# A change to a kernel

A Trainium2 kernel in raw Bass. Each change is traced through the code before it is run; then its result is given, and at the end why.

## The inputs

From the reference program:

~~~python
kernel_name = 'mk_flamingo_gated_d1_seqx_r8_ab13e3'
~~~

The reference program's inputs, by name, type and shape:

~~~text
x: float32 [16, 64, 128]
ctx_1024: float32 [16, 64, 128]
g_xattn: float32 [1]
g_ffn: float32 [1]
L0_xattn_Wk: float32 [128, 128]
L0_xattn_Wv: float32 [128, 128]
L0_xattn_bv: float32 [128]
L0_xattn_Wq: float32 [128, 128]
L0_xattn_bq: float32 [128]
L0_xattn_Wo: float32 [128, 128]
L0_xattn_bo: float32 [128]
L0_ffn_gate_w: float32 [8, 128]
L0_ffn_w1: float32 [512, 8, 128]
L0_ffn_b1: float32 [8, 512]
L0_ffn_w2: float32 [128, 8, 512]
L0_ffn_b2: float32 [8, 128]
~~~

## The kernel

This version passes the check below. Parts that the changes do not touch are left out, as marked.

~~~python
from contextlib import ExitStack
import concourse.bass as bass
from concourse import mybir
ALU = mybir.AluOpType
ACT = mybir.ActivationFunctionType
AX_X = mybir.AxisListType.X
F32, F16, BF16 = mybir.dt.float32, mybir.dt.float16, mybir.dt.bfloat16
I32, U32 = mybir.dt.int32, mybir.dt.uint32
P = 128
BATCH, SEQ = 16, 64
TOKENS = BATCH * SEQ
TILES = TOKENS // P
SIZES = [2, 2, 2, 2]
GROUPS = len(SIZES)
STARTS = [sum(SIZES[:g]) for g in range(GROUPS + 1)]
PIECES = [(0, 2), (2, 4), (4, 8)]
PARTS = 8
EXPERTS, TOP_K, FF = 8, 2, 512
BLOCKS = FF // P
SLOTS = TOP_K * TOKENS
SLOT_TILE = P
EDGES = TOKENS // SLOT_TILE
REGION = TOKENS + SLOT_TILE
FIRST_ROW = SLOT_TILE
PAD_ROW = FIRST_ROW + EXPERTS * REGION
N_TILES = (SLOTS - EXPERTS) // SLOT_TILE + EXPERTS
FURTHER = N_TILES - EXPERTS
EARLY = 4
# ... lines 29 to 35 stand in the diff
ROW = P + 2
TARGET, GATE = P, P + 1
NO_TARGET = 4 * SLOTS
EPS = 1e-5
WSCALE = 16.0
# ... lines 41 to 47 stand in the diff
    QUERIES: [8.7, 10.5, 13.4, 18.2],
    COPY_QUERIES: [9.5, 11.3, 14.5, 19.3],
    SCORES: [10.0, 11.8, 15.8, 19.9],
    MAXIMUM: [11.3, 12.7, 16.6, 23.9],
    EXPONENT: [12.1, 13.8, 17.5, 24.6],
# ... lines 53 to 67 left out
    RANKS: [20.4, 23.1, 30.7, 35.5],
    FILL: [21.0, 24.6, 32.4, 36.7],
    SEND_A: [22.0, 27.1, 33.5, 38.5],
    SEND_B: [24.6, 29.7, 36.0, 41.1],
    W1_HIGH: [14.9, 20.6, 22.5, 26.3],
# ... lines 73 to 79 stand in the diff
HIGH_PARTS = 4
WQ, WK, WV, WOT, GATEW, BQ, BV, BO, GX, GF, B1 = 0, P, 2 * P, 3 * P, 4 * P, 4 * P + 8, 4 * P + 9, 4 * P + 10, 5 * P + 10, 5 * P + 11, 5 * P + 12
WCOLS = B1 + EXPERTS * BLOCKS
def gated_block(nc, x, ctx_t, wpack, b2, w1, w2, out):
    ctx = ExitStack()
    with ctx:
        def sb(name, shape, dt):
            return ctx.enter_context(nc.sbuf_tensor(name, shape, dt))
        def sem(name):
            return ctx.enter_context(nc.semaphore(name))
        rows_dram = nc.dram_tensor("dispatched", [PAD_ROW + SLOT_TILE, ROW], I32, kind="Internal").ap()
# ... lines 91 to 93 left out
        before = sb("before", [P, P], BF16)
# ... lines 95 to 97 left out
        region = sb("region", [1, EXPERTS], F32)
# ... lines 99 to 101 left out
        pad_from = sb("pad_from", [1, EXPERTS], I32)
# ... lines 103 to 105 left out
        lane = sb("lane", [P, 1], F32)
        token_i = sb("token_i", [P, TOKENS], I32)
# ... lines 108 to 110 left out
        tile_no = sb("tile_no", [P, FURTHER, EXPERTS], F32)
# ... lines 112 to 120 left out
        w1_sb = sb("w1_sb", [P, EXPERTS, FF], F32)
        w2_sb = sb("w2_sb", [P, EXPERTS, FF], F32)
        w1_hi = sb("w1_hi", [P, EXPERTS, FF], F16)
        w1_lo = sb("w1_lo", [P, EXPERTS, FF], F16)
# ... lines 125 to 157 left out
        index = sb("index", [P, TILES, EXPERTS], U32)
        choice = sb("choice", [P, TILES, TOP_K, EXPERTS], F32)
        chosen = sb("chosen", [P, TILES, EXPERTS], BF16)
# ... lines 161 to 164 left out
        place_k = sb("place_k", [P, TILES, TOP_K, EXPERTS], F32)
        slot = sb("slot", [P, TILES, TOP_K], U32)
        rows = sb("rows", [P, TILES, TOP_K, ROW], I32)
        counts = sb("counts", [P, EXPERTS], F32)
        over = sb("over", [P, EXPERTS, EDGES], F32)
        n_tiles = sb("n_tiles", [P, EXPERTS], F32)
        upto_n = sb("upto_n", [P, EXPERTS, EXPERTS], F32)
        ends = sb("ends", [P, EXPERTS], F32)
        past = sb("past", [P, FURTHER, EXPERTS], F32)
        past_n = sb("past_n", [P, FURTHER, EXPERTS], F32)
        tile_e = sb("tile_e", [P, FURTHER], F32)
        tile_base = sb("tile_base", [P, FURTHER], F32)
        tile_row = sb("tile_row", [P, FURTHER], F32)
        tile_row2 = sb("tile_row2", [P, FURTHER], F32)
        tile_rows = sb("tile_rows", [P, FURTHER], I32)
        tile_experts = sb("tile_experts", [P, FURTHER], I32)
        sel = sb("sel", [P, N_TILES], F16)
        pos = sb("pos", [P, TILES, EARLY], F32)
# ... lines 183 to 187 left out
        xs_t = sb("xs_t", [P, XS, 2, SLOT_TILE], F16)
        hid = sb("hid", [P, HIDS, BLOCKS, SLOT_TILE], F32)
        y_sb = sb("y_sb", [P, SCATTERED, P], F32)
        y_16 = sb("y_16", [P, LAST, 2, P], F16)
        last_i = sb("last_i", [P, LAST], I32)
        last_token = sb("last_token", [P, LAST], F32)
        whose = sb("whose", [P, LAST, TOKENS], F16)
        row_f, in_f = rows[:].bitcast(F32), in_rows[:].bitcast(F32)
        res = sb("res", [P, TILES, TOP_K, P], F32)
        out_sb = sb("out_sb", [P, TILES, P], F32)
        bank = [ctx.enter_context(nc.psum_tensor(f"bank{i}", [P, 512], F32)) for i in range(8)]
        once = bank[0]
        xnt_bank = bank[4]
        q_bank = bank[7]
        turn = [bank[1], bank[5]]
        probs_bank = [bank[2], bank[6]]
# ... lines 204 to 213 stand in the diff
        POOL_CHUNKS, DVE_CHUNKS = (1, 3), (0, 2)
        ld_x, ld_ctx, ld_w = [sem(f"ld_x{i}") for i in range(len(PIECES))], sem("ld_ctx"), sem("ld_w")
        ld_b, ld_w1, ld_w2 = sem("ld_b"), sem("ld_w1"), sem("ld_w2")
        pool_set, ident_ok, probs_zero, consts = sem("pool_set"), sem("ident_ok"), sem("probs_zero"), sem("consts")
        dve_set, ones_ok, pads_set, iotas, eps_added = sem("dve_set"), sem("ones_ok"), sem("pads_set"), sem("iotas"), sem("eps_added")
        zeroed = sem("zeroed")
        fused_ps, fused_ok, tanh_ok = sem("fused_ps"), sem("fused_ok"), sem("tanh_ok")
        bias_ok, xbias_ok, mean_set, region_set, numbers_set = sem("bias_ok"), sem("xbias_ok"), sem("mean_set"), sem("region_set"), sem("numbers_set")
# ... lines 222 to 231 left out
        placed = sem("placed")
        sent = sem("sent")
        high_ok, low_ok, hot_ok, first_ps, first_ok, first_out_ok, gated_ok = sem("high_ok"), sem("low_ok"), sem("hot_ok"), sem("first_ps"), sem("first_ok"), sem("first_out_ok"), sem("gated_ok")
        padded, pads_ok, filled = sem("padded"), sem("pads_ok"), sem("filled")
        count_ps, table_ok = sem("count_ps"), sem("table_ok")
        w1hi_ok, w1_ok, b2hi_ok, b2_ok = sem("w1hi_ok"), sem("w1_ok"), sem("b2hi_ok"), sem("b2_ok")
        loaded = [sem(f"loaded{t}") for t in range(N_TILES)]
        parts_ok, xs_in_ps, xs_ok, hid_in_ps, hid_ok = sem("parts_ok"), sem("xs_in_ps"), sem("xs_ok"), sem("hid_in_ps"), sem("hid_ok")
        y_in_ps, y_ok = sem("y_in_ps"), sem("y_ok")
        scattered = sem("scattered")
        zeros_set, cleared, tokens_set, y16_ok = sem("zeros_set"), sem("cleared"), sem("tokens_set"), sem("y16_ok")
        last_ps, whose_ok = [sem("last_ps0"), sem("last_ps1")], sem("whose_ok")
        ld_res, out_ok, pool_summed, pool_out_ok, stored = [sem(f"ld_res{i}") for i in range(len(chunks))], sem("out_ok"), sem("pool_summed"), sem("pool_out_ok"), sem("stored")
        x_view = x.rearrange("(t p) d -> p t d", p=P)
        out_view = out.rearrange("(t p) d -> p t d", p=P)
        res_view = results_dram.rearrange("(t p k) d -> p t k d", p=P, k=TOP_K)
        HALF = TILES // 2
        def experts_of(i, parts_of):
            return slice(i * EXPERTS // parts_of, (i + 1) * EXPERTS // parts_of)
        def group(g):
            return slice(STARTS[g], STARTS[g + 1])
# ... lines 253 to 260 left out
        def pad_experts(queue, a, b):
            at = nc.values_load_multi_w_load_instructions(
# ... lines 263 to 268 left out
        def _(sp):
# ... lines 270 to 275 left out
            sp.dma_start(w1_sb[:], w1).then_inc(ld_w1, 16)
            sp.dma_start(w2_sb[:], w2).then_inc(ld_w2, 16)
            sp.wait_ge(zeros_set, 1)
            sp.dma_start(results_dram.rearrange("(p j) d -> p j d", p=P), zeros[:, None, :].to_broadcast((P, SLOTS // P, P))).then_inc(cleared, 16)
            sp.wait_ge(pads_set, 1)
            sp.dma_start(rows_dram[PAD_ROW:PAD_ROW + SLOT_TILE, :], pad_rows[:]).then_inc(padded, 16)
            sp.wait_ge(pads_ok, 1)
# ... lines 283 to 287 left out
            for t in list(range(EARLY, EXPERTS)) + list(range(EARLY)):
                at = FIRST_ROW + t * REGION
                sp.dma_start(in_rows[:, t, :], rows_dram[at:at + SLOT_TILE, :]).then_inc(loaded[t], 16)
            sp.wait_ge(table_ok, 1)
            for u in range(FURTHER):
                if u % LOADS == 0:
                    first = table_values(sp, tile_rows, PAD_ROW, u)
                sp.dma_start(in_rows[:, EXPERTS + u, :], rows_dram[bass.ds(first[u % LOADS], SLOT_TILE), :]).then_inc(loaded[EXPERTS + u], 16)
# ... lines 296 to 302 stand in the diff
        def send(pool, g, t):
            pool.wait_ge(row_ok, g + 1)
            pool.wait_ge(rows_ok, t + 1)
            for k in range(TOP_K):
                pool.indirect_dma_start(rows_dram, bass.IndirectOffsetOnAxis(ap=slot[:, t, k:k + 1], axis=0),
                                        rows[:, t, k, :], None).then_inc(sent, 16)
        @block.gpsimd
        def _(pool):
# ... lines 311 to 313 left out
            pool.affine_select(out=ident[:], in_=ident[:], compare_op=ALU.not_equal, fill=1.0, base=0,
                               pattern=[[-1, P]], channel_multiplier=1).then_inc(ident_ok, 1)
            pool.iota(iota_i[:], [[1, EXPERTS]], base=0, channel_multiplier=0).then_inc(iotas, 1)
            pool.iota(region_i[:], [[REGION, EXPERTS]], base=FIRST_ROW, channel_multiplier=0).then_inc(iotas, 1)
            pool.iota(target[:], [[TOP_K * P, TILES], [1, TOP_K]], base=0, channel_multiplier=TOP_K).then_inc(iotas, 1)
            pool.iota(tile_i[:], [[1, FURTHER], [0, EXPERTS]], base=0, channel_multiplier=0).then_inc(iotas, 1)
            pool.iota(edge_i[:], [[0, EXPERTS], [SLOT_TILE, EDGES]], base=SLOT_TILE, channel_multiplier=0).then_inc(iotas, 1)
            pool.memset(probs[:], 0.0).then_inc(probs_zero, 1)
            pool.iota(lane_i[:], [[0, 1]], base=0, channel_multiplier=1).then_inc(iotas, 1)
            pool.iota(slot_i[:], [[1, SLOT_TILE]], base=0, channel_multiplier=0).then_inc(iotas, 1)
# ... lines 324 to 335 left out
            def root(to, with_eps, variance, power):
                nonlocal sums
                sums += 1
                pool.tensor_scalar(with_eps, variance, EPS, None, ALU.add).then_inc(eps_added, 1)
# ... lines 340 to 350 left out
            pool.tensor_copy(region_row[0:1, :, :], region_i[0:1, None, :].to_broadcast((1, max(SIZES), EXPERTS))).then_inc(region_set, 1)
            pool.tensor_copy(slot_no[:], slot_i[:]).then_inc(numbers_set, 1)
            pool.tensor_copy(rows[:, :, :, TARGET], target[:]).then_inc(numbers_set, 1)
# ... lines 354 to 356 left out
            for g in range(GROUPS):
                pool.tensor_tensor(x_bias[:, group(g), :], x_sb[:, group(g), :], out_bias[:, None, :].to_broadcast((P, SIZES[g], P)),
                                   ALU.add).then_inc(xbias_ok, 1)
            pool.tensor_copy(region[:], region_i[0:1, :]).then_inc(numbers_set, 1)
# ... lines 361 to 372 stand in the diff
                elif step == SEND_B:
                    send(pool, g, STARTS[g] + 1)
            limit = pool.to_reg(SLOTS - 1)
            pool.wait_ge(cleared, 16)
            for t in range(SCATTERED):
                if t < EARLY:
                    pool.wait_ge(gated_ok, t + 1)
                else:
                    pool.wait_ge(y_ok, t - EARLY + 1)
# ... lines 382 to 387 stand in the diff
                pool.tensor_tensor(out_sb[:, q, :], res[:, q, 0, :], x1[:, q, :], ALU.add).then_inc(pool_summed, 1)
                pool.wait_ge(pool_summed, i + 1)
                pool.tensor_tensor(out_sb[:, q, :], out_sb[:, q, :], res[:, q, 1, :], ALU.add).then_inc(pool_out_ok, 1)
        @block.scalar
        def _(act):
# ... lines 393 to 398 left out
            act.activation(fused[:, 0:P], once[:, 0:P], ACT.Copy)
            act.wait_ge(tanh_ok, 1)
            act.activation(fused[:, P:2 * P], once[:, P:2 * P], ACT.Copy, scale=tanhs[:, 0:1])
            act.activation(fused[:, 2 * P:], once[:, 2 * P:3 * P + 1 + EXPERTS], ACT.Copy).then_inc(fused_ok, 1)
            def copy_values(g):
                act.wait_ge(v_ps, g + 1)
                act.activation(v_sb[:, group(g), 0:P], turn[g % 2][:, 0:SIZES[g] * P].rearrange("p (t d) -> p t d", d=P),
                               ACT.Copy).then_inc(v_ok, 1)
            def copy_nt(g):
                act.wait_ge(xnt_ps, g + 1)
                act.activation(xn_t[:, tokens(g)], xnt_bank[:, 0:SIZES[g] * P], ACT.Copy).then_inc(xnt_ok, 1)
# ... lines 410 to 413 left out
            def exp_scores(g):
# ... lines 415 to 417 left out
                for h in range(2):
                    half = slice(h * SEQ, (h + 1) * SEQ)
                    act.activation(probs[half, group(g), half], s_sub[half, group(g), :], ACT.Exp,
                                   scale=SCORE_SCALE).then_inc(prob_ok, 1)
# ... lines 422 to 438 left out
            def root_near(g):
                act.wait_ge(eps_set, 1)
                act.wait_ge(var2_ok, g + 1)
                act.activation(log_var[:, group(g)], meanvar2[:, group(g), 1], ACT.Ln, bias=eps[:, 0:1]).then_inc(log_ok, 1)
                act.wait_ge(log_ok, g + 1)
                act.activation(near[:, group(g)], log_var[:, group(g)], ACT.Exp, scale=-0.5).then_inc(near_ok, 1)
            def weights_hi(to, at, loaded_all, made, i):
                act.wait_ge(loaded_all, 16)
                q = experts_of(i, HIGH_PARTS)
                act.activation(to[:, q], at[:, q], ACT.Copy, scale=WSCALE).then_inc(made, 1)
            def rows_high(g):
                act.wait_ge(rows_ok, STARTS[g + 1])
                act.activation(rows_16[:, group(g), 0, :], row_f[:, group(g), 0, 0:P], ACT.Copy).then_inc(high_ok, 1)
            def bias_high():
                act.wait_ge(ld_b, 32)
                act.wait_ge(pool_set, 6)
                act.activation(b2_16[0:2 * LANES, :], b2_in[:], ACT.Copy, scale=WSCALE).then_inc(b2hi_ok, 1)
            def copy_first(t):
                act.wait_ge(first_ps, t + 1)
                act.activation(xs_first[:, t, :, :], gather_ps[t % 2][:, 0:2 * P].rearrange("p (c s) -> p c s", c=2), ACT.Copy).then_inc(first_ok, 1)
# ... lines 459 to 464 stand in the diff
                elif step == COPY_NORM_T:
                    copy_nt(g)
                elif step == COPY_QUERIES:
                    copy_q(g)
                elif step == EXPONENT:
                    exp_scores(g)
# ... lines 471 to 476 stand in the diff
                elif step == EXP_LOGITS:
                    exp_logits(g)
                elif step == ROOT:
                    root_near(g)
                elif step == HIGH:
# ... lines 482 to 488 stand in the diff
            for t in range(N_TILES):
                if t < EARLY:
# ... lines 491 to 507 stand in the diff
                for _ in range(times):
                    pe.matmul(to, ones[:], ones[:, None, :].to_broadcast((P, 4, P)), start=True, stop=True)
            pe.wait_ge(ones_ok, 1)
            keep_clock(turn[0][:, :], CLOCK_START)
# ... lines 512 to 520 left out
            def values(g):
# ... lines 522 to 526 left out
                for j in range(SIZES[g]):
                    t = STARTS[g] + j
                    mm = pe.matmul(turn[g % 2][:, j * P:(j + 1) * P], ctx_sb[:, t * P:(t + 1) * P], fused[:, P:2 * P],
                                   start=True, stop=True)
                mm.then_inc(v_ps, 1)
            def norm_t(g):
# ... lines 533 to 535 left out
                for j in range(SIZES[g]):
                    mm = pe.transpose(xnt_bank[:, j * P:(j + 1) * P], xn[:, STARTS[g] + j, :], ident[:])
# ... lines 538 to 546 left out
            def scores(g):
# ... lines 548 to 552 left out
                for j in range(SIZES[g]):
                    for h in range(2):
                        at = (STARTS[g] + j) * P + h * SEQ
                        mm = pe.matmul(score[g % 2][h * SEQ:(h + 1) * SEQ, j * SEQ:(j + 1) * SEQ],
# ... lines 557 to 559 left out
            def probs_t(g):
# ... lines 561 to 563 left out
                for j in range(SIZES[g]):
                    mm = pe.transpose(probs_bank[g % 2][:, j * P:(j + 1) * P], probs[:, STARTS[g] + j, :], ident[:])
                mm.then_inc(pt_ps, 1)
            def attend(g):
# ... lines 568 to 571 left out
                for j in range(SIZES[g]):
                    mm = pe.matmul(score[g % 2][:, j * (P + 1):(j + 1) * (P + 1)], p_t[:, (STARTS[g] + j) * P:(STARTS[g] + j + 1) * P],
                                   v_sb[:, STARTS[g] + j, :], start=True, stop=True)
                mm.then_inc(o_ps, 1)
            def x1_turn(g):
                pe.wait_ge(x1_ok, STARTS[g + 1])
                for j in range(SIZES[g]):
                    mm = pe.transpose(turn[g % 2][:, j * P:(j + 1) * P], x1[:, STARTS[g] + j, :], ident[:])
                mm.then_inc(x1t_ps, 1)
            def route(g):
                pe.wait_ge(x1t_ok, g + 1)
                for j in range(SIZES[g]):
                    at = LOGIT + j * EXPERTS
                    mm = pe.matmul(turn[g % 2][:, at:at + EXPERTS], x1_t[:, (STARTS[g] + j) * P:(STARTS[g] + j + 1) * P],
                                   fused[:, 3 * P + 1:], start=True, stop=True)
                mm.then_inc(logit_ps, 1)
            def ranks(g):
# ... lines 589 to 595 left out
                def counted(u, j):
                    return chosen[:, u, None, :].to_broadcast((P, n - j, EXPERTS))
                pe.matmul(into(0), before[:], chosen[:, group(g), :], start=True, stop=False)
                mm = pe.matmul(into(0), ones[:], region_row[:, 0:n, :], start=False, stop=n == 1 and g == 0)
                for u in range(STARTS[g]):
                    mm = pe.matmul(into(0), ones[:], counted(u, 0), start=False, stop=n == 1 and u == STARTS[g] - 1)
                for j in range(1, n):
                    mm = pe.matmul(into(j), ones[:], counted(STARTS[g] + j - 1, j), start=False, stop=j == n - 1)
                mm.then_inc(rank_ps, 1)
            def gather(e):
# ... lines 606 to 616 stand in the diff
                mm.then_inc(first_ps, 1)
            def count():
                for t in range(TILES):
                    mm = pe.matmul(count_bank[:, COUNT:COUNT + EXPERTS], ones[:], chosen[:, t, :],
                                   start=t == 0, stop=t == TILES - 1)
                mm.then_inc(count_ps, 1)
            pe.wait_ge(ident_ok, 1)
            for step, g in ORDER:
                if step == VALUES:
                    values(g)
                elif step == NORM_T:
                    norm_t(g)
                elif step == QUERIES:
                    queries(g)
                elif step == SCORES:
# ... lines 632 to 640 left out
                elif step == RANKS:
                    ranks(g)
                    if g == GROUPS - 1:
                        count()
            def turn_rows(t):
                pe.wait_ge(parts_ok, t - EARLY + 1)
                to = xs_ps[t % 2][:, :].bitcast(F16)
                for c in range(2):
                    mm = pe.transpose(to[:, c * P:(c + 1) * P], parts[:, t % XS, c, :], ident16[:])
                mm.then_inc(xs_in_ps, 1)
            def hidden(t, e):
                if t < EARLY:
                    pe.wait_ge(first_ok, t + 1)
                    hi, lo = xs_first[:, t, 0, :], xs_first[:, t, 1, :]
                else:
                    pe.wait_ge(xs_ok, t - EARLY + 1)
# ... lines 657 to 724 stand in the diff
            def then(instruction):
                nonlocal done
                instruction.then_inc(dve, 1)
                done += 1
                return done
            v.memset(b2_in[:], 0.0).then_inc(zeroed, 1)
            v.memset(ones[:], 1.0).then_inc(ones_ok, 1)
            then(v.memset(region_row[:], 0.0))
# ... lines 733 to 735 left out
            v.tensor_scalar(mean_out[:], ident[:], 1.0 / P, None, ALU.subtract).then_inc(mean_set, 1)
            v.wait_ge(ld_w, 16)
            v.tensor_copy(out_bias[:], wp[:, BV:BV + 1].to_broadcast((P, P))).then_inc(dve_set, 1)
            def normalise(i):
                v.wait_ge(rstd_ok, i + 1)
                for t in range(*PIECES[i]):
                    v.tensor_scalar(xn[:, t, :], x_sb[:, t, :], meanvar[:, t, 0:1], rstd[:, t:t + 1],
                                    ALU.subtract, ALU.mult).then_inc(xn_ok, 1)
            for i, (a, b) in enumerate(PIECES):
                tiles = range(a, b)
                v.wait_ge(ld_x[i], 16)
                for t in tiles:
                    n = then(v.bn_stats(stats[:, t, :], x_sb[:, t, :]))
# ... lines 749 to 755 left out
            n = then(v.tensor_tensor(out_bias[:], fused[:, 2 * P + 1:3 * P + 1], wp[:, BO:BO + P], ALU.add))
            v.wait_ge(dve, n)
            v.wait_ge(tanh_ok, 1)
            v.tensor_scalar(out_bias[:], out_bias[:], tanhs[:, 0:1], None, ALU.mult).then_inc(bias_ok, 1)
            normalise(len(PIECES) - 1)
            def bias_low():
                v.wait_ge(b2hi_ok, 1)
# ... lines 763 to 776 stand in the diff
                v.wait_ge(high_ok, g + 1)
                v.tensor_tensor(rows_16[:, group(g), 1, :], row_f[:, group(g), 0, 0:P], rows_16[:, group(g), 0, :], ALU.subtract).then_inc(low_ok, 1)
            def score_max(g):
                s = score[g % 2][:, 0:SIZES[g] * SEQ].rearrange("p (j s) -> p j s", j=SIZES[g])
                v.wait_ge(s_ps, g + 1)
                n = then(v.tensor_reduce(s_max[:, group(g)], s, AX_X, ALU.max))
                v.wait_ge(dve, n)
                v.tensor_tensor(s_sub[:, group(g), :], s, s_max[:, group(g), None].to_broadcast((P, SIZES[g], SEQ)),
                                ALU.subtract).then_inc(sub_ok, 1)
            def residual(g):
# ... lines 787 to 789 left out
                n = then(v.reciprocal(rden[:, group(g)], attended[:, :, P]))
                v.wait_ge(dve, n)
                for j in range(SIZES[g]):
                    t = STARTS[g] + j
                    v.scalar_tensor_tensor(x1[:, t, :], attended[:, j, 0:P], rden[:, t:t + 1],
                                           x_bias[:, t, :], ALU.mult, ALU.add).then_inc(x1_ok, 1)
            def statistics(g):
                v.wait_ge(x1_ok, STARTS[g + 1])
# ... lines 798 to 805 left out
            def choose(g):
                def logits(t):
                    at = LOGIT + (t - STARTS[g]) * EXPERTS
# ... lines 809 to 821 left out
                v.tensor_tensor(chosen[:, group(g), :], choice[:, group(g), 0, :], choice[:, group(g), 1, :],
                                ALU.add).then_inc(chosen_ok, 1)
            def negated_means(g):
# ... lines 825 to 827 left out
                n = then(v.tensor_tensor(newton[:, group(g)], near_square[:, group(g)], half_var[:, group(g)], ALU.mult))
                v.wait_ge(dve, n)
                v.scalar_tensor_tensor(rstd2[:, group(g)], newton[:, group(g)], 1.5, near[:, group(g)], ALU.add, ALU.mult).then_inc(rstd2_ok, 1)
                v.wait_ge(rstd2_ok, g + 1)
                v.scalar_tensor_tensor(nbias[:, group(g)], meanvar2[:, group(g), 0], -1.0, rstd2[:, group(g)],
                                       ALU.mult, ALU.mult).then_inc(nbias_ok, 1)
            def gates(g):
                v.wait_ge(exps_ok, g + 1)
                n = then(v.tensor_reduce(exp_sum[:, group(g)], exps[:, group(g), :], AX_X, ALU.add))
                v.wait_ge(dve, n)
                n = then(v.reciprocal(exp_rec[:, group(g)], exp_sum[:, group(g)]))
                v.wait_ge(dve, n)
                then(v.scalar_tensor_tensor(row_f[:, group(g), :, GATE], exps[:, group(g), 0:TOP_K], tanhs[:, 1:2],
                                            exp_rec[:, group(g), None].to_broadcast((P, SIZES[g], TOP_K)), ALU.mult, ALU.mult))
# ... lines 842 to 861 stand in the diff
                    gates(g)
                    places(g)
                    slots(g)
            def weights_lo(to, at, hi, hi_made, made_lo, i):
                q = experts_of(i, PARTS)
# ... lines 867 to 875 stand in the diff
                elif step == STATS:
                    statistics(g)
                elif step == CHOOSE:
                    choose(g)
                elif step == NBIAS:
                    negated_means(g)
                elif step == W1_LOW:
                    weights_lo(w1_lo, w1_sb, w1_hi, w1hi_ok, w1_ok, g)
                elif step == FILL:
# ... lines 885 to 897 stand in the diff
            v.wait_ge(dve, n)
# ... lines 899 to 926 stand in the diff
                    v.wait_ge(xs_in_ps, t - EARLY - XS + 1)
                n = then(v.tensor_copy(parts[:, t % XS, 0, :], in_f[:, t, 0:P]))
                v.wait_ge(dve, n)
                v.tensor_tensor(parts[:, t % XS, 1, :], in_f[:, t, 0:P], parts[:, t % XS, 0, :], ALU.subtract).then_inc(parts_ok, 1)
# ... lines 931 to 942 stand in the diff
                if t < SCATTERED:
# ... lines 944 to 951 stand in the diff
                then(v.tensor_copy(token_no[:], token_i[:]))
                for t in range(SCATTERED, N_TILES):
                    v.wait_ge(loaded[t], 16)
                n = then(v.tensor_scalar(last_i[:], in_rows[:, SCATTERED:N_TILES, TARGET], 1, None, ALU.logical_shift_right))
                v.wait_ge(dve, n)
                n = then(v.tensor_copy(last_token[:], last_i[:]))
                v.wait_ge(dve, n)
            def one_hot(i):
                v.tensor_scalar(whose[:, i, :], token_no[:], last_token[:, i:i + 1], None, ALU.is_equal).then_inc(whose_ok, 1)
            def base_sum(c):
                q = chunks[c]
                v.wait_ge(ld_res[c], 16)
# ... lines 964 to 994 stand in the diff
                    v.wait_ge(pool_out_ok, POOL_CHUNKS.index(i) + 1)
                else:
                    v.wait_ge(dve, summed[DVE_CHUNKS.index(i)])
                v.tensor_tensor(out_sb[:, q, :], out_sb[:, q, :], sum_ps[i // 2][:, (i % 2) * 2 * P:(i % 2 + 1) * 2 * P].rearrange(
                    "p (t d) -> p t d", d=P), ALU.add).then_inc(out_ok, 1)
# ... lines 1000 to 1025 left out
~~~

## The check

Each version is built for the chip and then run in the instruction-level simulator with its race detector on. The run must end, and the outputs must be finite and agree with the reference within bounds. A version can fail by a data race, a semaphore race, a deadlock, NaN or inf, wrong values, a read of memory that it has not written, or a refusal by the build. The simulator fills memory that was never written with NaN and refuses most reads of bytes that still belong to an earlier tile. The race detector takes semaphore waits and drains, with what follows from them, as order. Queue order serves between TensorE's matmuls and transposes, except in the row-tile case below; on another engine it does not order a compute instruction's write after an earlier compute instruction's read, whatever the distance. It also counts as data races, when nothing orders them, two engines on one PSUM bank and 32-partition quadrant, reads included; two matmuls from different row tiles of one tiling mode into one bank and quadrant; and two Pool instructions in which different Q7 cores both read or both write the same 16 partitions, the cores being counted from each operand's start partition. A wait on an engine's compute instruction covers its earlier compute instructions. Most reads of SBUF or PSUM bytes last written under another tensor's name are refused, padding included.

## Change 1, to the kernel above

~~~diff
--- before.py
+++ after.py
@@ -29,7 +29,7 @@
 CLOCK_START = 9
 LOADS = 4
 LANES = 32
-HID_PS, HIDS, XS = 3, 3, 3
+HALVES, HIDS, XS = 2, 3, 3
 LAG = 2
 LAST, ONE_HOTS = 5, 10
 SCATTERED = N_TILES - LAST
@@ -41,7 +41,7 @@
 SCORE_SCALE = float(P) ** -0.5
 (NORM_T, COPY_NORM_T, QUERIES, COPY_QUERIES, SCORES, MAXIMUM, EXPONENT, PROBS_T, COPY_PROBS_T, VALUES,
  COPY_VALUES, ATTEND, RESIDUAL, X1_T, COPY_X1_T, STATS, ROOT, NBIAS, ROWS, ROUTE, CHOOSE, EXP_LOGITS,
- RANKS, FILL, SEND_A, SEND_B, W1_HIGH, W1_LOW, NUMBERS, HIGH, LOW) = range(31)
+ RANKS, FILL, SEND_A, SEND_B, W1_HIGH, W1_LOW, HIGH, LOW) = range(30)
 TIMES = {
     NORM_T: [7.5, 9.4, 11.2, 15.2],
     COPY_NORM_T: [8.1, 9.9, 11.8, 16.3],
@@ -73,7 +73,6 @@
     W1_LOW: [27.3],
     HIGH: [26.2, 30.8, 30.85, 34.5],
     LOW: [27.25, 34.3],
-    NUMBERS: [22.0],
 }
 ORDER = [(step, g) for _, step, g in sorted((TIMES[step][g], step, g) for step in TIMES for g in range(len(TIMES[step])))]
 W1_LOW_EARLY = 1
@@ -204,10 +203,10 @@
         score = [bank[3], bank[0]]
         LOGIT = max(SIZES) * P
         RANK, COUNT = LOGIT + max(SIZES) * EXPERTS, 0
-        gather_ps = [bank[4], bank[7]]
+        gather_ps = [bank[4], bank[0]]
         count_bank = bank[2]
         xs_ps = [bank[0], bank[4]]
-        hid_ps = [bank[1], bank[5], bank[3]]
+        hid_ps = [bank[1], bank[5], bank[3], bank[7]]
         y_ps = [bank[2], bank[6]]
         sum_ps = [bank[0], bank[4]]
         chunks = [slice(2 * i, 2 * i + 2) for i in range(4)]
@@ -296,7 +295,7 @@
             sp.wait_ge(scattered, 16 * SCATTERED)
             for i, q in enumerate(chunks):
                 sp.dma_start(res[:, q, :, :], res_view[:, q, :, :]).then_inc(ld_res[i], 16)
-            for i, q in enumerate(chunks):
+            for i, q in list(enumerate(chunks))[0::2]:
                 sp.wait_ge(out_ok, i + 1)
                 sp.dma_start(out_view[:, q, :], out_sb[:, q, :]).then_inc(stored, 16)
             sp.wait_ge(stored, 16 * len(chunks))
@@ -361,12 +360,11 @@
             pool.tensor_scalar(lane_at[:], lane_i[:], LANES - 0.5, -float(LANES), ALU.is_gt, ALU.mult).then_inc(numbers_set, 1)
             pool.tensor_copy(tile_no[:], tile_i[:]).then_inc(numbers_set, 1)
             pool.tensor_copy(edge[:], edge_i[:]).then_inc(numbers_set, 1)
+            pool.wait_ge(numbers_set, 6)
             pool.memset(zeros[:], 0.0).then_inc(zeros_set, 1)
-            pool.iota(token_i[:], [[1, TOKENS]], base=0, channel_multiplier=0).then_inc(tokens_set, 1)
             pool.memset(pad_rows[:], 0).then_inc(pool_set, 1)
             pool.wait_ge(pool_set, 10)
             pool.memset(pad_rows[:, TARGET:TARGET + 1], NO_TARGET).then_inc(pads_set, 1)
-            pool.wait_ge(numbers_set, 6)
             for step, g in ORDER:
                 if step == SEND_A:
                     send(pool, g, STARTS[g])
@@ -382,6 +380,8 @@
                 pool.indirect_dma_start(results_dram, bass.IndirectOffsetOnAxis(ap=in_rows[:].bitcast(U32)[:, t, TARGET:TARGET + 1], axis=0),
                                         y_sb[:, t, :], None, bounds_check=limit,
                                         oob_is_err=False).then_inc(scattered, 16)
+                if t == 1:
+                    pool.iota(token_i[:], [[1, TOKENS]], base=0, channel_multiplier=0).then_inc(tokens_set, 1)
             for i, c in enumerate(POOL_CHUNKS):
                 q = chunks[c]
                 pool.wait_ge(ld_res[c], 16)
@@ -459,6 +459,10 @@
             def first_out(t):
                 act.wait_ge(y_in_ps, t + 1)
                 act.activation(y_sb[:, t, :], y_ps[t % 2][:, 0:P], ACT.Copy).then_inc(first_out_ok, 1)
+            def first_gated(t):
+                act.wait_ge(loaded[t], 16)
+                act.wait_ge(first_out_ok, t + 1)
+                act.activation(y_sb[:, t, :], y_sb[:, t, :], ACT.Copy, scale=in_f[:, t, GATE:GATE + 1]).then_inc(gated_ok, 1)
             for step, g in ORDER:
                 if step == COPY_VALUES:
                     copy_values(g)
@@ -471,6 +475,8 @@
                 elif step == COPY_PROBS_T:
                     copy_pt(g)
                 elif step == ROWS:
+                    if g == GROUPS - 1:
+                        bias_high()
                     fill_rows(g)
                 elif step == COPY_X1_T:
                     copy_x1t(g)
@@ -482,7 +488,6 @@
                     rows_high(g)
                 elif step == W1_HIGH:
                     weights_hi(w1_hi, w1_sb, ld_w1, w1hi_ok, g)
-            bias_high()
             act.activation(gelu_first[:], tanhs[:], ACT.Gelu_apprx_tanh)
             experts = [slice(e, e + 1) for e in range(EXPERTS)]
             b1 = wp[:, B1:B1 + EXPERTS * BLOCKS].rearrange("p (e b) -> p e b", b=BLOCKS)
@@ -491,17 +496,25 @@
                     copy_first(t)
                 if t >= HIDS:
                     act.wait_ge(y_in_ps, t - HIDS + 1)
-                act.wait_ge(hid_in_ps, t + 1)
                 for b in range(BLOCKS):
-                    mm = act.activation(hid[:, t % HIDS, b, :], hid_ps[t % HID_PS][:, b * P:(b + 1) * P], ACT.Gelu_apprx_tanh,
+                    h = HALVES * t + b // HALVES
+                    if b % HALVES == 0:
+                        act.wait_ge(hid_in_ps, h + 1)
+                    mm = act.activation(hid[:, t % HIDS, b, :], hid_ps[h % len(hid_ps)][:, (b % HALVES) * P:(b % HALVES + 1) * P], ACT.Gelu_apprx_tanh,
                                         bias=b1[:, experts[t], b:b + 1], scale=1.0 / WSCALE)
-                mm.then_inc(hid_ok, 1)
-                if 1 <= t <= EARLY:
-                    first_out(t - 1)
+                    if b % HALVES == HALVES - 1:
+                        mm.then_inc(hid_ok, 1)
+                if 2 <= t < EARLY + 2:
+                    first_out(t - 2)
                 if t == EARLY:
                     act.wait_ge(table_ok, 1)
                 if EARLY <= t < EARLY + FURTHER / LOADS:
                     experts += [bass.ds(e, 1) for e in table_values(act, tile_experts, EXPERTS - 1, (t - EARLY) * LOADS)]
+                if EARLY + 1 <= t < 2 * EARLY + 1:
+                    first_gated(t - EARLY - 1)
+            for i, q in list(enumerate(chunks))[1::2]:
+                act.wait_ge(out_ok, i + 1)
+                act.dma_start(out_view[:, q, :], out_sb[:, q, :]).then_inc(stored, 16)
         @block.tensor
         def _(pe):
             def keep_clock(to, times):
@@ -606,11 +619,12 @@
                 if e == 0:
                     pe.wait_ge(xnt_ok, GROUPS)
                     pe.wait_ge(q_ok, GROUPS)
-                    pe.wait_ge(low_ok, GROUPS)
                 if e >= 2:
                     pe.wait_ge(first_ok, e - 1)
                 for t in range(TILES):
                     pe.wait_ge(hot_ok, e * TILES + t + 1)
+                    if e == 0 and t in STARTS:
+                        pe.wait_ge(low_ok, STARTS.index(t) + 1)
                     for c in range(2):
                         mm = pe.matmul(gather_ps[e % 2][:, c * P:(c + 1) * P], rows_16[:, t, c, :], hot[:, e, t, :],
                                        start=t == 0 and c == 0, stop=t == TILES - 1 and c == 1)
@@ -657,68 +671,69 @@
                     hi, lo = xs_t[:, t % XS, 0, :], xs_t[:, t % XS, 1, :]
                 if t < EXPERTS:
                     pe.wait_ge(w1_ok, t + 1)
-                if HID_PS <= t < LAG + HID_PS - 1:
-                    pe.wait_ge(hid_ok, t - HID_PS + 1)
                 for b in range(BLOCKS):
-                    to = hid_ps[t % HID_PS][:, b * P:(b + 1) * P]
+                    h = HALVES * t + b // HALVES
+                    to = hid_ps[h % len(hid_ps)][:, (b % HALVES) * P:(b % HALVES + 1) * P]
                     f = slice(b * P, (b + 1) * P)
                     pe.matmul(to, w1_hi[:, e, f], hi, start=True, stop=False)
                     pe.matmul(to, w1_hi[:, e, f], lo, start=False, stop=False)
                     mm = pe.matmul(to, w1_lo[:, e, f], hi, start=False, stop=True)
-                mm.then_inc(hid_in_ps, 1)
+                    if b % HALVES == HALVES - 1:
+                        mm.then_inc(hid_in_ps, 1)
             def output(t, e):
                 if 2 <= t < EARLY + 2:
                     pe.wait_ge(first_out_ok, t - 1)
                 if t >= EARLY + 2:
                     pe.wait_ge(y_ok, min(t - 1, SCATTERED) - EARLY)
                 if t - 2 >= SCATTERED:
-                    pe.wait_ge(y16_ok, t - 1 - SCATTERED)
+                    pe.wait_ge(y16_ok, 2 * (t - 1 - SCATTERED))
                 to = y_ps[t % 2][:, 0:P]
                 pe.matmul(to, sel[:, t:t + 1].to_broadcast((P, P)), b2_16[:], start=True, stop=False)
-                pe.wait_ge(hid_ok, t + 1)
                 for b in range(BLOCKS):
+                    if b % HALVES == 0:
+                        pe.wait_ge(hid_ok, HALVES * t + b // HALVES + 1)
                     mm = pe.matmul(to, hid[:, t % HIDS, b, :], w2_sb[:, e, b * P:(b + 1) * P], start=False, stop=b == BLOCKS - 1)
                 mm.then_inc(y_in_ps, 1)
             def sum_last(t):
                 i = t - SCATTERED
-                pe.wait_ge(y16_ok, i + 1)
                 if i == 0:
                     pe.wait_ge(whose_ok, LAST)
                     pe.wait_ge(xs_ok, N_TILES - EARLY)
-                for h in range(2):
-                    for j in range(HALF):
-                        to = sum_ps[h][:, j * P:(j + 1) * P]
-                        at = whose[:, i, (h * HALF + j) * P:(h * HALF + j + 1) * P]
-                        pe.matmul(to, at, y_16[:, i, 0, :], start=i == 0 and j == 0, stop=False)
-                        mm = pe.matmul(to, at, y_16[:, i, 1, :], start=False, stop=i == LAST - 1 and j == HALF - 1)
-                    if i == LAST - 1:
-                        mm.then_inc(last_ps[h], 1)
+                for c in range(2):
+                    pe.wait_ge(y16_ok, 2 * i + c + 1)
+                    for h in range(2):
+                        for j in range(HALF):
+                            to = sum_ps[h][:, j * P:(j + 1) * P]
+                            at = whose[:, i, (h * HALF + j) * P:(h * HALF + j + 1) * P]
+                            mm = pe.matmul(to, at, y_16[:, i, c, :], start=i == 0 and j == 0 and c == 0, stop=i == LAST - 1 and j == HALF - 1 and c == 1)
+                        if i == LAST - 1 and c == 1:
+                            mm.then_inc(last_ps[h], 1)
             experts = [slice(e, e + 1) for e in range(EXPERTS)]
             for t in range(EARLY):
                 gather(t)
-                if t == 1:
+                if t == 2:
                     pe.wait_ge(ld_w2, 16)
                     pe.wait_ge(b2_ok, 1)
                     pe.wait_ge(pads_ok, 1)
-                if t >= 1:
-                    output(t - 1, experts[t - 1])
+                if t >= 2:
+                    output(t - 2, experts[t - 2])
                 hidden(t, experts[t])
+            output(EARLY - 2, experts[EARLY - 2])
             for t in range(EARLY, EARLY + LAG):
                 turn_rows(t)
-            output(EARLY - 1, experts[EARLY - 1])
-            for t in range(EARLY, N_TILES + LAG + 1):
+            for t in range(EARLY, N_TILES + 2):
                 if t < N_TILES:
                     hidden(t, experts[t])
-                if t + LAG < N_TILES:
-                    turn_rows(t + LAG)
                 if t == EARLY:
                     pe.wait_ge(table_ok, 1)
                 if EARLY <= t < EARLY + FURTHER / LOADS:
                     experts += [bass.ds(e, 1) for e in table_values(pe, tile_experts, EXPERTS - 1, (t - EARLY) * LOADS)]
-                if EARLY + LAG <= t < N_TILES + LAG:
-                    output(t - LAG, experts[t - LAG])
-                if t - LAG - 1 >= SCATTERED:
-                    sum_last(t - LAG - 1)
+                if t <= N_TILES:
+                    output(t - 1, experts[t - 1])
+                if t + LAG < N_TILES:
+                    turn_rows(t + LAG)
+                if t - 2 >= SCATTERED:
+                    sum_last(t - 2)
         @block.vector
         def _(v):
             done = 0
@@ -763,14 +778,14 @@
                 low = slice(LANES, 2 * LANES)
                 v.scalar_tensor_tensor(b2_16[low, :], b2_in[low, :], WSCALE, b2_16[low, :], ALU.mult, ALU.subtract).then_inc(b2_ok, 1)
             def lanes():
-                v.wait_ge(numbers_set, 6)
                 n = then(v.tensor_tensor(lane[:, 0:1], lane_at[:], lane_i[:], ALU.add))
                 v.wait_ge(dve, n)
                 then(v.tensor_scalar(sel[:, 0:EXPERTS], tile_no[:, 0:EXPERTS, 0], lane[:, 0:1], 1.0 / WSCALE, ALU.is_equal, ALU.mult))
             pos_made = {}
-            def one_hots(e):
+            v.wait_ge(numbers_set, 6)
+            def one_hots(e, a=0, b=TILES):
                 v.wait_ge(dve, pos_made[GROUPS - 1])
-                for t in range(TILES):
+                for t in range(a, b):
                     v.tensor_scalar(hot[:, e, t, :], slot_no[:], float(FIRST_ROW + e * REGION), pos[:, t, e:e + 1],
                                     ALU.add, ALU.is_equal).then_inc(hot_ok, 1)
             def rows_low(g):
@@ -842,20 +857,30 @@
             def places(g):
                 v.wait_ge(rank_ps, g + 1)
                 ranked = turn[g % 2][:, RANK:RANK + SIZES[g] * EXPERTS].rearrange("p (j e) -> p j e", j=SIZES[g])
+                pos_made[g] = then(v.tensor_tensor(pos[:, group(g), :], chosen[:, group(g), 0:EARLY], ranked[:, :, 0:EARLY], ALU.mult))
                 v.tensor_tensor(place_k[:, group(g), :, :], choice[:, group(g), :, :],
                                 ranked[:, :, None, :].to_broadcast((P, SIZES[g], TOP_K, EXPERTS)), ALU.mult).then_inc(placed, 1)
-                if g == GROUPS - 1:
-                    rows_low(GROUPS - 2)
+            def slots(g):
                 v.wait_ge(placed, g + 1)
-                pos_made[g] = then(v.tensor_tensor(pos[:, group(g), :], place_k[:, group(g), 0, 0:EARLY], place_k[:, group(g), 1, 0:EARLY], ALU.add))
-            def slots(g):
                 with nc.allow_low_precision(reason="a sum of one row number below 2 ** 24 and zeros, taken in FP32 and stored as an integer"):
                     v.tensor_reduce(slot[:, group(g), :], place_k[:, group(g), :, :], AX_X, ALU.add).then_inc(row_ok, 1)
+            counts_made = []
+            def counted():
+                v.wait_ge(count_ps, 1)
+                counts_made.append(then(v.tensor_copy(counts[:], count_bank[:, COUNT:COUNT + EXPERTS])))
+            def pads():
+                v.wait_ge(dve, counts_made[0])
+                v.tensor_tensor(pad_from[:], counts[0:1, :], region[:], ALU.add).then_inc(pads_ok, 1)
             def fill_rows_of(g):
                 if g == GROUPS - 1:
                     places(g)
-                    rows_low(g)
-                    one_hots(0)
+                    counted()
+                    one_hots(0, 0, STARTS[2])
+                    pads()
+                    rows_low(2)
+                    one_hots(0, STARTS[2], STARTS[3])
+                    rows_low(3)
+                    one_hots(0, STARTS[3])
                     gates(g)
                     slots(g)
                 else:
@@ -867,9 +892,7 @@
                 v.wait_ge(hi_made, i * HIGH_PARTS // PARTS + 1)
                 v.scalar_tensor_tensor(to[:, q, :], at[:, q, :], WSCALE, hi[:, q, :], ALU.mult, ALU.subtract).then_inc(made_lo, 1)
             for step, g in ORDER:
-                if step == NUMBERS:
-                    lanes()
-                elif step == MAXIMUM:
+                if step == MAXIMUM:
                     score_max(g)
                 elif step == RESIDUAL:
                     residual(g)
@@ -885,13 +908,16 @@
                     fill_rows_of(g)
                 elif step == LOW:
                     rows_low(g)
-            v.wait_ge(count_ps, 1)
-            n = then(v.tensor_copy(counts[:], count_bank[:, COUNT:COUNT + EXPERTS]))
-            v.wait_ge(dve, n)
-            v.tensor_tensor(pad_from[:], counts[0:1, :], region[:], ALU.add).then_inc(pads_ok, 1)
+            lanes()
+            def low_weights(i):
+                weights_lo(w1_lo, w1_sb, w1_hi, w1hi_ok, w1_ok, i)
             one_hots(1)
+            low_weights(1)
             bias_low()
-            weights_lo(w1_lo, w1_sb, w1_hi, w1hi_ok, w1_ok, 1)
+            one_hots(2)
+            low_weights(2)
+            one_hots(3)
+            low_weights(3)
             n = then(v.tensor_tensor(over[:], counts[:, :, None].to_broadcast((P, EXPERTS, EDGES)), edge[:], ALU.is_gt))
             v.wait_ge(dve, n)
             n = then(v.tensor_reduce(n_tiles[:], over[:], AX_X, ALU.add))
@@ -899,28 +925,25 @@
             n = then(v.tensor_tensor(upto_n[:], upto[:], n_tiles[:, None, :].to_broadcast((P, EXPERTS, EXPERTS)), ALU.mult))
             v.wait_ge(dve, n)
             n = then(v.tensor_reduce(ends[:], upto_n[:], AX_X, ALU.add))
-            v.wait_ge(dve, n)
-            one_hots(2)
-            weights_lo(w1_lo, w1_sb, w1_hi, w1hi_ok, w1_ok, 2)
-            n = then(v.tensor_tensor(past[:], tile_no[:], ends[:, None, :].to_broadcast((P, FURTHER, EXPERTS)), ALU.is_ge))
-            v.wait_ge(dve, n)
-            then(v.tensor_reduce(tile_e[:], past[:], AX_X, ALU.add))
-            n = then(v.tensor_tensor(past_n[:], past[:], n_tiles[:, None, :].to_broadcast((P, FURTHER, EXPERTS)), ALU.mult))
-            v.wait_ge(dve, n)
-            n = then(v.tensor_reduce(tile_base[:], past_n[:], AX_X, ALU.add))
-            v.wait_ge(dve, n)
-            for e in range(3, EARLY):
-                one_hots(e)
-                weights_lo(w1_lo, w1_sb, w1_hi, w1hi_ok, w1_ok, e)
-            then(v.tensor_scalar(sel[:, EXPERTS:], tile_e[:], lane[:, 0:1], 1.0 / WSCALE, ALU.is_equal, ALU.mult))
-            then(v.tensor_scalar(tile_experts[:], tile_e[:], float(EXPERTS - 1), None, ALU.min))
-            n = then(v.tensor_tensor(tile_row[:], tile_no[:, :, 0], tile_base[:], ALU.subtract))
-            v.wait_ge(dve, n)
-            n = then(v.tensor_scalar(tile_row2[:], tile_e[:], float(REGION // SLOT_TILE), FIRST_ROW / SLOT_TILE + 1.0, ALU.mult, ALU.add))
-            v.wait_ge(dve, n)
-            n = then(v.tensor_tensor(tile_base[:], tile_row[:], tile_row2[:], ALU.add))
-            v.wait_ge(dve, n)
-            v.tensor_scalar(tile_rows[:], tile_base[:], float(SLOT_TILE), float(PAD_ROW), ALU.mult, ALU.min).then_inc(table_ok, 1)
+            low_weights(4)
+            def table_bases():
+                v.wait_ge(dve, n)
+                m = then(v.tensor_tensor(past[:], tile_no[:], ends[:, None, :].to_broadcast((P, FURTHER, EXPERTS)), ALU.is_ge))
+                v.wait_ge(dve, m)
+                then(v.tensor_reduce(tile_e[:], past[:], AX_X, ALU.add))
+                m = then(v.tensor_tensor(past_n[:], past[:], n_tiles[:, None, :].to_broadcast((P, FURTHER, EXPERTS)), ALU.mult))
+                v.wait_ge(dve, m)
+                return then(v.tensor_reduce(tile_base[:], past_n[:], AX_X, ALU.add))
+            def table_rows(bases):
+                v.wait_ge(dve, bases)
+                m = then(v.tensor_tensor(tile_row[:], tile_no[:, :, 0], tile_base[:], ALU.subtract))
+                then(v.tensor_scalar(sel[:, EXPERTS:], tile_e[:], lane[:, 0:1], 1.0 / WSCALE, ALU.is_equal, ALU.mult))
+                then(v.tensor_scalar(tile_experts[:], tile_e[:], float(EXPERTS - 1), None, ALU.min))
+                m = then(v.tensor_scalar(tile_row2[:], tile_e[:], float(REGION // SLOT_TILE), FIRST_ROW / SLOT_TILE + 1.0, ALU.mult, ALU.add))
+                v.wait_ge(dve, m)
+                m = then(v.tensor_tensor(tile_base[:], tile_row[:], tile_row2[:], ALU.add))
+                v.wait_ge(dve, m)
+                v.tensor_scalar(tile_rows[:], tile_base[:], float(SLOT_TILE), float(PAD_ROW), ALU.mult, ALU.min).then_inc(table_ok, 1)
             def split_rows(t):
                 v.wait_ge(loaded[t], 16)
                 if t >= EARLY + XS:
@@ -931,12 +954,8 @@
             def copy_rows(t):
                 v.wait_ge(xs_in_ps, t - EARLY + 1)
                 if t >= EARLY + XS:
-                    v.wait_ge(hid_in_ps, t - XS + 1)
+                    v.wait_ge(hid_in_ps, HALVES * (t - XS + 1))
                 v.tensor_copy(xs_t[:, t % XS, :, :], xs_ps[t % 2][:, :].bitcast(F16)[:, 0:2 * SLOT_TILE].rearrange("p (c s) -> p c s", c=2)).then_inc(xs_ok, 1)
-            def first_gated(t):
-                v.wait_ge(loaded[t], 16)
-                v.wait_ge(first_out_ok, t + 1)
-                v.tensor_scalar(y_sb[:, t, :], y_sb[:, t, :], in_f[:, t, GATE:GATE + 1], None, ALU.mult).then_inc(gated_ok, 1)
             def gated(t):
                 v.wait_ge(y_in_ps, t + 1)
                 gate = in_f[:, t, GATE:GATE + 1]
@@ -944,8 +963,8 @@
                     v.tensor_scalar(y_sb[:, t, :], y_ps[t % 2][:, 0:P], gate, None, ALU.mult).then_inc(y_ok, 1)
                 else:
                     i = t - SCATTERED
-                    n = then(v.tensor_scalar(y_16[:, i, 0, :], y_ps[t % 2][:, 0:P], gate, None, ALU.mult))
-                    v.wait_ge(dve, n)
+                    v.tensor_scalar(y_16[:, i, 0, :], y_ps[t % 2][:, 0:P], gate, None, ALU.mult).then_inc(y16_ok, 1)
+                    v.wait_ge(y16_ok, 2 * i + 1)
                     v.scalar_tensor_tensor(y_16[:, i, 1, :], y_ps[t % 2][:, 0:P], gate, y_16[:, i, 0, :], ALU.mult, ALU.subtract).then_inc(y16_ok, 1)
             def last_tokens():
                 v.wait_ge(tokens_set, 1)
@@ -964,31 +983,31 @@
                 n = then(v.tensor_tensor(out_sb[:, q, :], res[:, q, 0, :], x1[:, q, :], ALU.add))
                 v.wait_ge(dve, n)
                 return then(v.tensor_tensor(out_sb[:, q, :], out_sb[:, q, :], res[:, q, 1, :], ALU.add))
-            weights_lo(w1_lo, w1_sb, w1_hi, w1hi_ok, w1_ok, EARLY)
+            bases = table_bases()
             for t in range(EARLY, EARLY + LAG):
                 split_rows(t)
             for t in range(EARLY, EARLY + LAG):
                 copy_rows(t)
-            weights_lo(w1_lo, w1_sb, w1_hi, w1hi_ok, w1_ok, EARLY + 1)
             split_rows(EARLY + LAG)
-            for i in range(EARLY + 2, PARTS):
-                weights_lo(w1_lo, w1_sb, w1_hi, w1hi_ok, w1_ok, i)
-            for t in range(EARLY):
-                first_gated(t)
-            for t in range(EARLY, N_TILES + LAG):
+            low_weights(5)
+            table_rows(bases)
+            for t in range(EARLY, N_TILES + 1):
                 if t + LAG < N_TILES:
                     copy_rows(t + LAG)
                 if t + LAG + 1 < N_TILES:
                     split_rows(t + LAG + 1)
-                if t >= EARLY + LAG:
-                    gated(t - LAG)
+                if t + 2 in (6, 7):
+                    low_weights(t + 2)
+                if t - 1 >= EARLY:
+                    gated(t - 1)
+                if t == N_TILES - 2:
+                    summed = [base_sum(DVE_CHUNKS[0])]
+                if t == N_TILES - 1:
+                    summed.append(base_sum(DVE_CHUNKS[1]))
                 if t == ONE_HOTS:
                     last_tokens()
                 if ONE_HOTS < t <= ONE_HOTS + LAST:
                     one_hot(t - ONE_HOTS - 1)
-                if t == N_TILES + LAG - 2:
-                    summed = [base_sum(DVE_CHUNKS[0])]
-            summed.append(base_sum(DVE_CHUNKS[1]))
             for i, q in enumerate(chunks):
                 v.wait_ge(last_ps[i // 2], 1)
                 if i in POOL_CHUNKS:
~~~

### Trace

1. The hunks, in diff order.
 - Constants: `HID_PS` becomes `HALVES` = 2; step NUMBERS is removed.
 - Banks: gather uses 4 and 0, and `hid_ps` uses 1, 5, 3, 7.
 - SP stores chunks 0 and 2 and ACT stores 1 and 3; `stored`, `out_ok`.
 - Pool: the `numbers_set` wait moves up; the `token_i` iota moves into the scatter loop.
 - ACT: `first_gated` is new there, `bias_high` is earlier, `hid_in_ps`/`hid_ok` count halves, and `first_out` lags by 2.
 - PE: `low_ok` is waited per group, the hidden halves are new, output lags by 1, and `sum_last` splits on c.
 - DVE: `pos` comes from `chosen`; counts, pads, lanes, one-hots, low weights, the table, `y16_ok` (two per tile) and the main loop are reordered.

2. Constants. The step tuple has 10 + 12 + 8 = 30 names, matching `range(30)`. `N_TILES` = 2040//128 + 8 = 23, `FURTHER` 15, `SCATTERED` 18, `LAST` 5, `STARTS` [0,2,4,6,8].

3. Does `hidden` overwrite a bank ACT has not read, now that its `hid_ok` wait is gone? Half h = 2t + b//2 uses `hid_ps[h % 4]`, so tile t reuses the banks of t-2.
 - PE order is hidden 0, hidden 1, output 0, hidden 2, output 1, hidden 3, output 2, then hidden(4), output(3), hidden(5), and so on.
 - Output(t-2) always precedes hidden(t) and waits for `hid_ok` up to 2(t-2)+2, which is both halves. In a middle trip, hidden(10) follows output(8), which waits for 18. Tiles 0 and 1 use distinct banks.
 - ACT reads bank h only after `hid_in_ps` h+1, set by the second column block of that bank. Closed.

4. First use of these banks.
 - Banks 1 and 5 were `turn`, and bank 3 was a score bank. `gather(0)` waits on `hot_ok`, which comes after `places(3)` and the residuals on DVE. `hidden(0)` waits on `first_ok`, which follows ACT's whole ORDER loop.
 - Bank 7 was `q_bank`; gather waits `q_ok` for all groups.
 - Bank 0 as `gather_ps[1]` was the odd score bank, and `hot_ok` covers its last DVE read.
 - Later `turn_rows(4)` writes bank 0. `hidden(3)` has waited `first_ok` 4, so `copy_first(3)` is done; bank 4 likewise with `copy_first(2)`. Closed.

5. Output banks 2 and 6. Bank 2 holds the counts. `counted()` reads them before `pads()`, and PE waits `pads_ok` before output(0).
 - Output(2) waits `first_out_ok` 1, output(5) waits 4.
 - Output(6) waits `y_ok` 1, which is gated(4).
 - Output(19) and output(20) wait `y_ok` 14, which is gated(17).
 - Output(20) also waits `y16_ok` 2, and output(22) waits 6, which finishes gated(20). Each is the previous user of its bank.

6. Can ACT and PE block each other? `first_out(0)` comes at ACT t=2, after gelu(2), and needs output(0), which PE issues before hidden(2). At t=5 `first_out(3)` needs output(3), issued before hidden(5); output(3) needs `first_out_ok` 2, from ACT t=3. The `hid` slot wait at t is for output(t-3). ACT's `table_ok` wait at t=4 needs DVE past `copy_rows(5)`, which needs `turn_rows(5)` after output(2); that needs `hid_ok` 6, from ACT t=2. No cycle.

7. DVE against PE. At DVE t, `copy_rows(t+2)` needs `turn_rows(t+2)`, which PE issues after output(t-1). That output needs gates up to t-3, while DVE has done t-2 by then.
 - t=4: `copy_rows(6)` needs `xs_in_ps` 3, after output(3) and `table_ok`. DVE has already run `table_rows`.
 - t=5: `copy_rows(7)` waits `hid_in_ps` 2·5 = 10, hidden(4), the last reader of that `xs_t` slot.
 - `split_rows(7)` waits `xs_in_ps` 1, so slot 1 of `parts` is free. `xs_ps` reuse at `turn_rows(t+2)` follows hidden(t), which waited for `xs_ok` of tile t.
 - Low weights: 0 in ORDER, 1 to 5 before the loop, 6 and 7 at t=4 and 5. The order matches `w1_ok` t+1, and none is late enough to stall a copy DVE is itself waiting on.

8. End of the loops. PE t=20 runs hidden(20), output(19), turn_rows(22), sum_last(18). The last waits `xs_ok` 19, which is `copy_rows(22)` at DVE t=20, following that turn; no cycle. Its `y16_ok` 1 comes from gated(18) at DVE t=19. PE t=23 runs output(22), and t=24 runs sum_last(22), whose `y16_ok` waits of 9 and 10 come from gated(22) at DVE t=23.
 - `base_sum(0)` at DVE t=21 waits for the 18 scatters, whose last gate was done at t=18. The second `base_sum` is chunk 2 at t=22, so `summed` has two entries.

9. Does reordering c outside h and j spoil accumulation? Only i=0, c=0, j=0 starts each bank. The other columns find clear bits and overwrite, then accumulate, which is one of the idioms the Trainium skill's PSUM page gives. `last_ps[h]` rises on the last matmul of that bank. `y_16[:, i, 0, :]` is complete at 2i+1 and the remainder at 2i+2. DVE waits 2i+1 before reading its own first half.

10. `pos` is now `chosen * ranked`. `chosen` is the sum of the two choice masks, so the value is the old sum, with 0 and 1 exact in BF16. Only one input is in PSUM. `chosen` was consumed by the PE ranks before `rank_ps`; the ranks' wait lines are left out, but that matmul already needed `chosen`. `place_k` is the later PSUM read, so any wait on `placed` or `row_ok` covers both. `slots` waits `placed` g+1.

11. Gather order. DVE runs one-hots 0 to 3, pads, low 2, one-hots 4 and 5, low 3, one-hots 6 and 7. PE at t=4 waits `hot_ok` 5 and `low_ok` 3; at t=6, `hot_ok` 7 and `low_ok` 4. All come in DVE order, and `low_ok` carries `high_ok` with it for the ACT half of `rows_16`.

12. Lanes, sel and the table. `lanes()` precedes `bias_low`, whose `b2_ok` PE awaits before output(0), so `sel` 0:8 is written. `sel` 8: precedes `table_ok`. Is the closure's `n` in `table_bases` stale? The helpers called or defined between have local `n`, so it still numbers `ends`. `tile_base` is overwritten after a wait on `tile_row2`, which covers the earlier read by `tile_row`. `counts` is ordered by the wait in `pads`.

13. Numbers. The increments are slot_no, target, region, lane_at, tile_no and edge: six. DVE's wait comes after `bias_ok` and all `normalise` calls, which Pool's earlier work could need, so no cycle shows in the printed lines. `region` and `edge` reads follow it.

14. `first_gated` on ACT. It waits `loaded[t]` and its own `first_out_ok` t+1, then writes `y_sb[:, t]` in place; a `[P,1]` scale with Copy is an ACTIVATE operand. Pool waits `gated_ok`, which carries both the values and the `TARGET` offsets. The loads of tiles 0 to 3 do not depend on ACT's loop.

15. `token_i` is written after scatter 1, which needs `gated_ok` 2 at ACT t=6. DVE asks for `tokens_set` at t=10, and hidden(6) needs only DVE t=4. No cycle.

16. `bias_high` waits `ld_b` 32 and `pool_set` 6. The issuing lines are left out, but Pool's printed `pool_set` work precedes its sends. Stores: the four increments total 64, the single awaited total, so queue order is irrelevant. A DMA from ACT is legal, and `out_ok` i+1 comes in order from DVE.

17. No fault was met. The riskiest new access is PE's reuse of hidden banks without its own wait; `pe.wait_ge(hid_ok, HALVES * t + b // HALVES + 1)` in the preceding output closes it. The remaining doubt lies in the left-out waits around `bias_high` and the ranks. The forecast is a pass.

Verdict before the run: it passes the check (chance of passing: 86 in 100).

### Result

The version passed the check. It also gave the right result on a Trainium2 chip.

## Why change 1 passed

A near version failed with a data race:

~~~text
PsumBankConflict: PSUM bank conflict (core 0): PE WRITE(bank1) and the earlier DVE READ(bank1) both use PSUM bank 1, partitions 0-31, and nothing orders them: the earlier instruction is DVE instruction #71 and engine PE is only synchronized with DVE instructions through #70.
Prior Instruction I-2976 : DVE TensorTensor out=[dt.float32@pos_set:[[32, 128], [1, 8]]] in=[dt.bfloat16@chosen_set:[[64, 128], [8, 2], [1, 4]], dt.float32@bank1_set+272:[[512, 128], [8, 2], [1, 4]]] op=AluOpType.mult  update:S[dve]++1
[cut]
~~~

From that version to this one:

~~~diff
--- before.py
+++ after.py
@@ -858,7 +858,7 @@
                 v.wait_ge(rank_ps, g + 1)
                 ranked = turn[g % 2][:, RANK:RANK + SIZES[g] * EXPERTS].rearrange("p (j e) -> p j e", j=SIZES[g])
+                pos_made[g] = then(v.tensor_tensor(pos[:, group(g), :], chosen[:, group(g), 0:EARLY], ranked[:, :, 0:EARLY], ALU.mult))
                 v.tensor_tensor(place_k[:, group(g), :, :], choice[:, group(g), :, :],
                                 ranked[:, :, None, :].to_broadcast((P, SIZES[g], TOP_K, EXPERTS)), ALU.mult).then_inc(placed, 1)
-                pos_made[g] = then(v.tensor_tensor(pos[:, group(g), :], chosen[:, group(g), 0:EARLY], ranked[:, :, 0:EARLY], ALU.mult))
             def slots(g):
                 v.wait_ge(placed, g + 1)
~~~

The change makes `pos` a second VectorE read of the rank bank: `ranked` now feeds both `pos` and `place_k`. That read must end before TensorE reuses `turn[g % 2]`.

`place_k` carries `.then_inc(placed, 1)`, and `pos` is issued just before it. By the check's rule, a wait on an engine's compute instruction covers its earlier compute instructions, so a wait on `place_k` also covers the `pos` read.

The near version issued `pos` after `place_k`. Its message names a multiply into `pos` reading `chosen` and `bank1` at +272. With `LOGIT` = 2 * 128 = 256 and `RANK` = 256 + 2 * 8 = 272, this is the ranked block. `pos_set` and `chosen_set` carry no offset, so it is group 0. That read is DVE #71, and PE is ordered only through #70, likely `place_k`. The PE writer is not named; it is likely `values(2)`, which writes `turn[0]`. Its wait lines are left out, so a wait on `placed` is inferred from the message.

Moving the `pos` line above `place_k` puts the read under that wait. The deciding rules are the check's bank and quadrant rule and its coverage rule. The Trainium skill's PSUM page says such an overlap raises `PSUM_COLLISION` on trn2; no chip run of the near version is shown.

The trace in hindsight. The forecast was right. Step 10 decided it: "`place_k` is the later PSUM read, so any wait on `placed` or `row_ok` covers both". That is the order the near version lacked, though the step named no later PE writer of the bank.

The last step ranked the reuse of hidden banks above this read; that reuse is closed by the `hid_ok` waits in `output`, as step 3 found.

Steps 10 and 16 rest in part on left-out lines: the waits in `ranks` and the issue of the `ld_b` loads. The last step's doubts about `bias_high` and those waits are settled by the passing run, for the simulator's check and for the chip run reported.

To carry over. When a change adds a second PSUM read on the same engine beside one whose semaphore later releases the bank to TensorE, check that the new read is issued before the compute instruction carrying that increment, or that the bank's next writer waits for the new read too.
